# A change to a kernel

A Trainium2 kernel in raw Bass. Each change is traced through the code before it is run; then its result is given, and at the end why.

## The inputs

From the reference program:

~~~python
kernel_name = 'mk_perceiver_d4_seqx_r8_a6d029'
~~~

The reference program's inputs, by name, type and shape:

~~~text
x: float32 [32, 32, 128]
ctx_1024: float32 [32, 257, 128]
fside_Bx16xSxS2_0: float32 [32, 16, 32, 257]
mask_BxS2_bk1: bool [32, 257]
L0_xattn_Wk: float32 [128, 128]
L0_xattn_Wv: float32 [128, 128]
L0_xattn_bv: float32 [128]
L0_xattn_Wq: float32 [128, 128]
L0_xattn_bq: float32 [128]
L0_xattn_Wo: float32 [128, 128]
L0_xattn_bo: float32 [128]
L0_attn_Wq: float32 [128, 128]
L0_attn_Wk: float32 [128, 128]
L0_attn_Wv: float32 [128, 128]
L0_attn_Wg: float32 [128, 128]
L0_attn_Wo: float32 [128, 128]
L0_attn_gamma: float32 [128]
L0_attn_beta: float32 [128]
L0_ffn_Wg: float32 [128, 8]
L0_ffn_Ws1: float32 [128, 256]
L0_ffn_Ws3: float32 [128, 256]
L0_ffn_Ws2: float32 [256, 128]
L0_ffn_We1: float32 [8, 128, 256]
L0_ffn_We3: float32 [8, 128, 256]
L0_ffn_We2: float32 [8, 256, 128]
L1_xattn_Wq: float32 [128, 1024]
L1_xattn_Wkv: float32 [128, 2048]
L1_xattn_Wo: float32 [1024, 128]
L1_xattn_bo: float32 [128]
L1_attn_wq: float32 [128, 128]
L1_attn_wk: float32 [32, 128]
L1_attn_wv: float32 [32, 128]
L1_attn_wo: float32 [128, 128]
L1_ffn_gate_w: float32 [128, 4]
L1_ffn_gate_b: float32 [4]
L1_ffn_dp_w1: float32 [128, 64]
L1_ffn_dp_b1: float32 [64]
L1_ffn_dp_w2: float32 [64, 1]
L1_ffn_dp_b2: float32 [1]
L1_ffn_ew1: float32 [4, 128, 256]
L1_ffn_eb1: float32 [4, 256]
L1_ffn_ew2: float32 [4, 256, 128]
L1_ffn_eb2: float32 [4, 128]
L2_xattn_Wq: float32 [128, 128]
L2_xattn_Wk: float32 [128, 128]
L2_xattn_Wv: float32 [128, 128]
L2_xattn_Wo: float32 [128, 128]
L2_xattn_W1: float32 [512, 128]
L2_xattn_b1: float32 [512]
L2_xattn_W2: float32 [128, 512]
L2_xattn_b2: float32 [128]
L2_xattn_g1: float32 [128]
L2_xattn_be1: float32 [128]
L2_xattn_g2: float32 [128]
L2_xattn_be2: float32 [128]
L2_attn_Wq: float32 [128, 128]
L2_attn_bq: float32 [128]
L2_attn_Wk: float32 [128, 128]
L2_attn_bk: float32 [128]
L2_attn_Wv: float32 [128, 128]
L2_attn_bv: float32 [128]
L2_attn_Wo: float32 [128, 128]
L2_attn_bo: float32 [128]
L2_attn_rel_bias: float32 [32, 16]
L2_attn_W1: float32 [128, 128]
L2_attn_b1: float32 [128]
L2_attn_W2: float32 [128, 128]
L2_attn_b2: float32 [128]
L2_ffn_Wg: float32 [4, 128, 4]
L2_ffn_bg: float32 [4, 4]
L2_ffn_W1: float32 [4, 128, 512]
L2_ffn_b1: float32 [4, 512]
L2_ffn_W2: float32 [4, 512, 128]
L2_ffn_b2: float32 [4, 128]
L3_xattn_Wq: float32 [128, 128]
L3_xattn_bq: float32 [128]
L3_xattn_Wk: float32 [128, 128]
L3_xattn_bk: float32 [128]
L3_xattn_Wv: float32 [128, 128]
L3_xattn_bv: float32 [128]
L3_xattn_Wo: float32 [128, 128]
L3_xattn_bo: float32 [128]
L3_attn_W_qkv: float32 [384, 128]
L3_attn_W_proj: float32 [128, 128]
L3_attn_b_proj: float32 [128]
L3_attn_ln_gamma: float32 [128]
L3_attn_ln_beta: float32 [128]
L3_attn_spatial_centers: float32 [128, 2]
L3_ffn_U1: float32 [128, 32]
L3_ffn_V1: float32 [32, 512]
L3_ffn_b1: float32 [512]
L3_ffn_U2: float32 [512, 32]
L3_ffn_V2: float32 [32, 128]
L3_ffn_b2: float32 [128]
~~~

## The kernel

This version passes the check below. Parts that the changes do not touch are left out, as marked.

~~~python
from contextlib import ExitStack
import concourse.bass as bass
from concourse import mybir
F32 = mybir.dt.float32
I32 = mybir.dt.int32
ALU = mybir.AluOpType
ACT = mybir.ActivationFunctionType
AX = mybir.AxisListType.X
P = 128
B = 32
S = 32
NT = B * S // P
TOK = B * S
KEYS = 257
KPAD = 260
H = 16
HG = 4
DK = 8
# ... lines 19 to 39 left out
    at, spans = 0, {}
# ... lines 41 to 48 left out
ROWS = ["l0x_bo", "l0a_gamma", "l0a_beta", "l1x_bo", "l1f_b2_0", "l1f_b2_1", "l1f_b2_2", "l1f_b2_3",
# ... lines 50 to 52 left out
SMALL_L1GATE, SMALL_DPB2, SMALL_L2GATE = 0, 4, 8
# ... lines 54 to 60 left out
        self.i, self.per, self.start = None, {}, {}
# ... lines 62 to 64 left out
    def up(self, name, k=1):
        self.n[name] = self.n.get(name, 0) + k
        return self.value(name)
# ... lines 68 to 81 left out
def perceiver(nc, ctxT, ctxN, fside, mask, wpack, wrows, l1x_w, units, relb, x_in, out):
    ctx = ExitStack()
    with ctx:
# ... lines 85 to 88 left out
        X = sb("X", [P, NT, P])
        XN = sb("XN", [P, NT, P])
        XNT = sb("XNT", [P, TOK])
        Y = sb("Y", [P, NT, P])
        Z = sb("Z", [P, NT, P])
        ZT = sb("ZT", [P, TOK])
        OT = sb("OT", [P, TOK])
        ACC = sb("ACC", [P, NT, P])
        ACCB = sb("ACCB", [P, NT, P])
# ... lines 98 to 102 left out
        SM = sb("SM", [P, 1456])
# ... lines 104 to 106 left out
        PS = ctx.enter_context(nc.psum_tensor("PS", [P, 8, 512], F32))
        PSF = PS[:, :, :].rearrange("p b n -> p (b n)")
        def w(name):
            a, n = SPANS[name]
            return W[:, a:a + n]
# ... lines 112 to 117 left out
        def col(name, n=1):
            a = SPANS["cols"][0] + COLS[name]
            return W[:, a:a + n]
        def ar(a, n):
            return AR[:, a:a + n]
        ident = w("ident")
        eps_col = SM[:, 504:505]
        z_scale, z_shift = SM[:, 506:507], SM[:, 507:508]
        names = """act_ran dve_ran pool_ran
# ... lines 127 to 137 left out
            gate_mm gate_hidden gate_entropy gate_shift gate_act expert_weights
            up_ready act_half h_ready down_ready down_used
            y_w_ready y_w_taken yq_ready yq_taken ys_ready yclip yexp yu_ready yu_taken yt_ready yt_taken
            yo_ready yo_taken yl_mm yl_copied yl_turned yl_clip yl_exp yl_ready
# ... lines 142 to 148 stand in the diff
        sig = {n: ctx.enter_context(nc.semaphore(n)) for n in names}
# ... lines 150 to 208 left out
        c_max = [SM[:, a + 16 * g:a + 16 * g + 16] for a in (64, 520) for g in range(HG)]
        c_sum = [SM[:, a:a + 64] for a in (600, 664)]
        c_recT = [SM[:, 1200 + P * half:1200 + P * half + P] for half in range(2)]
# ... lines 212 to 221 stand in the diff
        c_tokens = ar(2048, 3072)
        c_pairs = ar(14336, 3072)
        staged = lambda k: c_tokens.rearrange("p (u k x) -> p k u x", u=H, k=3)[:, k]
        pair_part = lambda k: c_pairs.rearrange("p (c k m) -> p k m c", c=H, k=3)[:, k]
        def to_pairs(u):
            return (c_pairs[DK * u:DK * u + DK, :].rearrange("i (c y) -> i c y", c=H),
# ... lines 228 to 236 left out
        f_w = SM[:, 128:200].rearrange("p (t e) -> p t e", t=NT)
        g_l = SM[:, 200:264]
        g_e = SM[:, 264:328]
        g_m = SM[:, 328:336]
        g_k = SM[:, 336:344]
        g_rank = SM[:, 344:408]
        g_a = ar(4096, 512)
        g_b = ar(4608, 512)
        g_h = ar(5120, TOK)
        g_z = SM[:, 408:480].rearrange("p (j t) -> p j t", j=9)
        LAYERS_FF = {
# ... lines 248 to 356 left out
        def _(pe):
# ... lines 358 to 369 left out
            def keep_clock(k, times, cols=512):
                for _ in range(times):
                    pe.matmul(PS[:, k, 0:cols], ident, W[:, 0:cols], start=True, stop=True, skip_group_check=True)
            def half_taken(hh):
                name = ("turned_a", "turned_d")[hh]
                pe.wait_ge(sig[name], seen.up(name))
            def x_written(hh, k):
                pe.wait_ge(sig[("x_half_a", "x_half_d")[hh]], k)
# ... lines 378 to 398 left out
                def up(q, hh, first=False):
                    if hh == 0:
                        pe.wait_ge(sig[f"unit_landed{q}"], seen.up(f"unit_landed{q}", 16))
                    for c in range(2):
                        if not first:
                            pe.wait_ge(sig["h_ready"], seen.up("h_ready"))
                        m = pe.matmul(bank(2 * c), WB[:, q, 128 * c:128 * c + 128],
                                      src[:, 512 * hh:512 * hh + 512], start=True, stop=True)
                        if gated:
                            m = pe.matmul(bank(2 * c + 1), WB[:, q, UNIT + 128 * c:UNIT + 128 * c + 128],
                                          src[:, 512 * hh:512 * hh + 512], start=True, stop=True)
                        m.then_inc(sig["up_ready"], 1)
# ... lines 411 to 529 left out
            def carry_half(hh, src):
                pe.matmul(bank(6 + hh), ident, flat(src)[:, 512 * hh:512 * hh + 512], start=True, stop=False,
                          skip_group_check=True)
# ... lines 533 to 594 left out
            keep_clock(2, 2)
            turn(XN)
            x_written(0, 2)
            for t in range(NT):
                if t % 4 == 0:
                    half_taken(t // 4)
# ... lines 601 to 607 stand in the diff
            def y_q(c, j):
# ... lines 609 to 626 left out
            def y_l(first):
                if not first:
                    pe.wait_ge(sig["yl_clip"], seen.up("yl_clip"))
                for k in range(4):
                    m = pe.matmul(PS[32 * k:32 * k + 32, 3, :], c_lastT,
                                  y_Q[:, k, :, :].rearrange("p h n -> p (h n)"), start=True, stop=True,
                                  skip_group_check=True)
# ... lines 634 to 740 left out
            def c_weigh(u):
# ... lines 742 to 745 left out
                for i in range(16):
                    tt, b = i // 4, i % 4
                    for v in (u, u + 1):
                        g = v % 4
                        at = P * (16 * half + i) + 32 * g
                        m = pe.matmul(PS[32 * g:32 * g + 32, 4 * half, 32 * i:32 * i + 32], c_vb[:, at:at + 32],
                                      c_pt[v][:, P * tt + 32 * b:P * tt + 32 * b + 32], start=True, stop=True,
                                      skip_group_check=True)
# ... lines 754 to 768 left out
            def fill(hh, src):
                pe.matmul(bank(6 + hh), ident, flat(src)[:, 512 * hh:512 * hh + 512], start=True, stop=False,
                          skip_group_check=True)
# ... lines 772 to 776 left out
            def self_attention(q, k, v, o, wrote, causal, bias=None):
# ... lines 778 to 781 left out
                first, second = (0, 1), (2, 3)
# ... lines 783 to 825 left out
                if bias:
                    pe.wait_ge(sig["bias_ready"], bias)
# ... lines 828 to 837 left out
                project_half(1, w(o))
# ... lines 839 to 846 stand in the diff
                    c_values(6 + half, 2, c_v[:, 512 * half:512 * half + 512])
                taken("ck_taken", "ck_taken_d", "bias_taken_r")
                c_scores(0, (0, 1), query)
                c_scores(0, (2, 3), query)
                taken("ck_taken_p", "pair_q")
                c_scores(1, (0, 1), query)
                taken("cv_taken", "cv_taken")
# ... lines 854 to 872 left out
            pe.wait_ge(sig["w_l1"], 16)
# ... lines 874 to 897 stand in the diff
                def x_keys(k, first=False):
# ... lines 899 to 925 left out
                def x_pv(k, first=False, last=False):
# ... lines 927 to 934 left out
                    for g in range(HG):
                        pe.matmul(PS[32 * g:32 * g + 32, 1, 384:448], sel,
                                  x_m[q][:, g, :, :].rearrange("p a f -> p (a f)"), start=True, stop=True,
                                  skip_group_check=True)
                    for c in range(2):
                        for g in range(HG):
                            m = pe.matmul(PS[32 * g:32 * g + 32, 1, 256:384], x_v[k][:, c, 32 * g:32 * g + 32],
                                          x_pt[:, c, P * g:P * g + P], start=(c == 0), stop=(c == 1),
                                          skip_group_check=True)
# ... lines 944 to 981 left out
                if bias:
                    pe.wait_ge(sig["bias_ready"], bias)
                carry(src)
                pe.wait_ge(sig["x_out"], seen.up("x_out", B if biased else B + 1))
            pe.wait_ge(sig["w_l2"], 16)
            turn(XN)
            wide(2, w("l2x_q"), XNT, True).then_inc(sig["xq_mm"], 1)
            cross("l2x_k", "l2x_v", True, XN)
            project(OT, w("l2x_o"))
            keep_clock(2, 1)
            turn(Z)
            ff("l2x", ZT)
            keep_clock(2, 9)
            seen.up("norm_act", 4)
            seen.up("norm_ready", 4)
            turn(XN)
            pe.wait_ge(sig["acc_ready"], 1)
# ... lines 999 to 1009 left out
            pe.wait_ge(sig["pair_out_pool"], 16 * (H - 11))
# ... lines 1011 to 1018 left out
            def hidden(hh):
                name = ("lin_taken", "lin_taken_d")[hh]
                pe.wait_ge(sig[name], seen.up(name))
# ... lines 1022 to 1025 left out
            def moe_round(r):
                turn(XN) if r == 0 else turn(ACC, "down_used")
                src = XNT if r == 0 else ZT
                def gates():
# ... lines 1030 to 1059 left out
        def _(act):
            seen = Tally(act)
            def f(o, i, fn=ACT.Identity, **k):
                return act.activation(o, i, fn, **k)
            def prepare(fn):
                f(SM[:, 592:593], ident[:, 0:1], fn).then_inc(sig["act_ran"], 1)
                act.wait_ge(sig["act_ran"], seen.up("act_ran"))
# ... lines 1067 to 1084 left out
            def turned(dst, then=None, carried=False, **affine):
# ... lines 1086 to 1089 left out
                if carried:
                    act.copy(flat(X)[:, 0:512], PS[:, 6, :]).then_inc(sig["x_half_a"], 1)
# ... lines 1092 to 1098 stand in the diff
                    if gated:
                        for c in range(2):
                            act.wait_ge(sig["up_ready"], seen.up("up_ready"))
                            if not landed:
                                act.wait_ge(sig["h_ready"], seen.up("h_ready"))
                            f(f_s[c], PS[:, 2 * c, :], fn).then_inc(sig["act_half"], 1)
                            act.wait_ge(sig["act_half"], seen.up("act_half"))
                        return
                    for c in range(2):
                        act.wait_ge(sig["up_ready"], seen.up("up_ready"))
                        if c == 0 and not landed:
                            act.wait_ge(sig["down_ready"], seen.up("down_ready"))
                        f(f_h[hh][:, c, :], PS[:, 2 * c, :], fn,
# ... lines 1112 to 1117 stand in the diff
                trips = (nu - 2) // 2
                if trips > 0:
                    def body(i):
                        for q in (1, 0):
                            for hh in range(2):
                                half(q, hh)
                    per = {"up_ready": 8, "act_half": 8, "h_ready": 8} if gated else \
                        {"up_ready": 8, "h_ready": 8, "down_ready": 4}
                    seen.loop(trips, per, body)
                half(1, 0)
                half(1, 1)
                if nu % 2:
                    half(0, 0)
                    half(0, 1)
                if gated:
                    seen.up("h_ready", 2)
                    seen.up("down_ready", 2 * nu)
                else:
                    seen.up("down_ready", 2)
# ... lines 1137 to 1188 left out
            for hh in range(2):
# ... lines 1190 to 1192 left out
                f(le[:, t4, :], PS[:, b4, 0:256], ACT.Exp).then_inc(sig["act_ran"], 1)
# ... lines 1194 to 1199 left out
            def weight_products(m_out):
                dst, scale = ((y_A, float(DH1) ** -0.5), (y_M, 1.0))[m_out]
                for k in range(4):
                    act.wait_ge(sig["y_w_ready"], seen.up("y_w_ready"))
                    f(dst[:, 4 * k:4 * k + 4, :], PS[:, 2 + k, :].rearrange("p (h n) -> p h n", h=4),
                      scale=scale).then_inc(sig["y_w_taken"], 1)
# ... lines 1206 to 1209 left out
            turned(ZT[:, :])
            norm(carried_tile, XN)
            turned(XNT[:, :], ACT.Sigmoid, True)
# ... lines 1213 to 1218 stand in the diff
            def y_q(j, first):
# ... lines 1220 to 1222 left out
                act.copy(y_Q[:, :, 4 * j:4 * j + 4, :],
# ... lines 1224 to 1226 left out
            def y_exp(k, first):
# ... lines 1228 to 1231 left out
                f(y_P[q], y_C, ACT.Exp).then_inc(sig["yexp"], 1)
                act.wait_ge(sig["yexp"], seen.up("yexp"))
            def y_last_copy():
                act.wait_ge(sig["yl_mm"], seen.up("yl_mm"))
                act.copy(y_S, PS[:, 3, :]).then_inc(sig["yl_copied"], 1)
                act.wait_ge(sig["yl_copied"], seen.up("yl_copied"))
            def y_last_exp(first):
# ... lines 1239 to 1241 left out
                f(y_pl, y_lc, ACT.Exp).then_inc(sig["yl_exp"], 1)
# ... lines 1243 to 1300 left out
            def self_attention(scale, second_norm=False):
# ... lines 1302 to 1310 left out
                for half in range(2):
# ... lines 1312 to 1316 left out
                    f(c_q[:, 512 * half:512 * half + 512], PS[:, 4, :], scale=scale).then_inc(sig["cq_taken"], 1)
                    act.wait_ge(sig["cq_taken"], seen.up("cq_taken"))
                    if not half:
                        act.wait_ge(sig["ck_ready"], seen.up("ck_ready", 2))
                        c_keys(5, 16, 16, (0, 1))
                for hh, name in enumerate(("x_half_a", "x_half_d")):
                    act.copy(flat(X)[:, 512 * hh:512 * hh + 512], PS[:, 6 + hh, :]).then_inc(sig[name], 1)
# ... lines 1324 to 1341 left out
                c_weighed(1)
# ... lines 1343 to 1361 stand in the diff
                    f(x_k[k % 2], PS[:, 0, 0:KEYS], bias=col(bk) if bk else 0.0).then_inc(sig["xk_taken"], 1)
                    act.wait_ge(sig["xk_taken"], seen.up("xk_taken"))
                def x_turned(first=False):
# ... lines 1365 to 1367 left out
                    act.copy(x_pt[:, :, 0:256], PS[:, 6, :].rearrange("p (c n) -> p c n", c=2))\
# ... lines 1369 to 1371 left out
                def x_exp(q, g):
                    if g % 2 == 0:
                        act.wait_ge(sig["xmax"], seen.up("xmax"))
                    src, scale = (PS[:, 2 + g, 0:KEYS], 1.0) if bk else (x_s[q][:, g, :], -1.0)
# ... lines 1376 to 1394 left out
            turned(XNT[:, :], ACT.Exp)
            cross(None)
            norm(carried_tile, Z)
            turned(ZT[:, :], LAYERS_FF["l2x"][1], scale=z_scale, bias=z_shift)
            ff("l2x")
            norm(tile_of(ACC), Z)
            norm(tile_of(X), XN)
            turned(XNT[:, :], ACT.Exp)
            act.wait_ge(sig["lin_ready"], seen.up("lin_ready"))
            for k in (0, 2):
                if k:
                    act.wait_ge(sig["lin_ready"], seen.up("lin_ready", 2))
                f(staged(k), PSF[:, TOK + TOK * k:2 * TOK + TOK * k].rearrange("p (u x) -> p u x", u=H),
                  bias=col("l2a_b" + "qkv"[k])).then_inc(sig["pair_staged"], 1)
                act.wait_ge(sig["pair_staged"], seen.up("pair_staged"))
            act.wait_ge(sig["pair_staged_d"], 1)
# ... lines 1411 to 1418 stand in the diff
            for h in (0, 1):
                name = "ck_taken" if h else "act_ran"
                f(dst[:, h], of, scale=w("mask4")[:, h:h + 1]).then_inc(sig[name], 1)
                act.wait_ge(sig[name], seen.up(name))
            act.copy(c_q[:, 512:1024].rearrange("p (m c) -> p m c", c=H), pair_part(0)[:, 32:64, :])                .then_inc(sig["pair_q"], 1)
# ... lines 1424 to 1432 left out
            act.wait_ge(sig["c_out"], 4)
# ... lines 1434 to 1439 left out
            f(OT[:, 0:512], PS[:, 2, :], bias=col("l2a_b1")).then_inc(sig["lin_taken"], 1)
# ... lines 1441 to 1443 left out
            def gate_exp():
                act.wait_ge(sig["gate_shift"], seen.up("gate_shift"))
                f(g_e[:, 0:32], g_e[:, 0:32], ACT.Exp).then_inc(sig["gate_act"], 1)
# ... lines 1447 to 1467 left out
        def _(dve):
            seen = Tally(dve)
            def tt(o, a, b, op):
                return dve.tensor_tensor(o, a, b, op)
# ... lines 1472 to 1509 left out
            def turned(dst, carried=False, g=None, b=None):
# ... lines 1511 to 1516 left out
                dve.wait_ge(sig["turned_d"], seen.up("turned_d"))
# ... lines 1518 to 1534 stand in the diff
                dve.wait_ge(sig["dve_ran"], seen.up("dve_ran"))
                rk = g_rank[:, 0:NT * E]
                dve.tensor_reduce(rk, g_a[:, 0:pairs].rearrange("p (m j) -> p m j", j=E), AX, ALU.add)\
                    .then_inc(sig["dve_ran"], 1)
                dve.wait_ge(sig["dve_ran"], seen.up("dve_ran"))
            def share(E, weights):
                rk = g_rank[:, 0:NT * E].rearrange("p (t e) -> p t e", t=NT)
                we = weights[:, 0:NT * E].rearrange("p (t e) -> p t e", t=NT)
                tt(rk, rk, we, ALU.mult).then_inc(sig["dve_ran"], 1)
                dve.wait_ge(sig["dve_ran"], seen.up("dve_ran"))
                dve.tensor_reduce(g_m, rk, AX, ALU.add).then_inc(sig["dve_ran"], 1)
                dve.wait_ge(sig["dve_ran"], seen.up("dve_ran"))
                dve.reciprocal(g_m, g_m).then_inc(sig["dve_ran"], 1)
                dve.wait_ge(sig["dve_ran"], seen.up("dve_ran"))
                tt(f_w[:, :, 0:E], rk, g_m.unsqueeze(2).broadcast_to([P, NT, E]), ALU.mult)\
                    .then_inc(sig["expert_weights"], 1)
                dve.wait_ge(sig["expert_weights"], seen.up("expert_weights"))
            def softmax_gates():
                gl = g_l[:, 0:32].rearrange("p (t e) -> p t e", t=NT)
                ge = g_e[:, 0:32].rearrange("p (t e) -> p t e", t=NT)
                dve.tensor_reduce(g_m, gl, AX, ALU.max).then_inc(sig["dve_ran"], 1)
# ... lines 1556 to 1562 stand in the diff
                    for c in range(2):
                        dve.wait_ge(sig["act_half"], seen.up("act_half"))
                        tt(f_h[hh][:, c, :], PS[:, 2 * c + 1, :], f_s[c], ALU.mult).then_inc(sig["h_ready"], 1)
                        dve.wait_ge(sig["h_ready"], seen.up("h_ready"))
                def add(e, hh):
                    dve.wait_ge(sig["down_ready"], seen.up("down_ready"))
                    for t in range(4):
                        y = PS[:, 4 + hh, 128 * t:128 * t + 128]
                        a = into[:, 4 * hh + t, :]
                        if weighed:
                            ins = dve.scalar_tensor_tensor(out=a, in0=y, scalar=f_w[:, 4 * hh + t, bass.ds(e, 1)],
                                                           in1=a, op0=ALU.mult, op1=ALU.add)
                        else:
                            ins = tt(a, y, a, ALU.add)
                        name = "down_used" if t == 3 else "dve_ran"
                        ins.then_inc(sig[name], 1)
                        seen.up(name)
                        if t == 3:
                            dve.wait_ge(sig[name], seen.up(name, 0))
                def last_unit(e):
# ... lines 1583 to 1587 left out
                    stats(tile_of(into), range(4, NT))
                    moments(1)
                def unit(e):
                    for hh in range(2):
                        hidden(1 - hh)
# ... lines 1593 to 1599 stand in the diff
                    hidden(1)
                    last_unit(7)
                else:
                    per = {"down_ready": 4, "down_used": 4, "dve_ran": 12}
                    if layer == "l2f":
# ... lines 1605 to 1713 left out
                dve.tensor_scalar(lq[:, t4, :], PS[:, b4, 0:256], 0.0, None, ALU.max).then_inc(sig["dve_ran"], 1)
# ... lines 1715 to 1725 left out
            dve.tensor_reduce(r1, qk.rearrange("p (m d) -> p m d", d=DK), AX, ALU.add).then_inc(sig["dve_ran"], 1)
# ... lines 1727 to 1731 left out
            dve.tensor_reduce(r2, qs.rearrange("p (m d) -> p m d", d=DK), AX, ALU.add).then_inc(sig["dve_ran"], 1)
            dve.wait_ge(sig["dve_ran"], seen.up("dve_ran"))
            dve.tensor_scalar(r2, r2, 1e-6, None, ALU.add).then_inc(sig["dve_ran"], 1)
# ... lines 1735 to 1739 left out
            tt(lv.rearrange("p (m d) -> p m d", d=DK), lv.rearrange("p (m d) -> p m d", d=DK),
                   r1.unsqueeze(2).broadcast_to([P, 128, DK]), ALU.mult).then_inc(sig["dve_ran"], 1)
# ... lines 1742 to 1744 left out
            for hh in range(2):
# ... lines 1746 to 1748 left out
                tt(flat(Z)[:, s], flat(Z)[:, s], flat(ACC)[:, s], ALU.mult).then_inc(sig["dve_ran"], 1)
                dve.wait_ge(sig["dve_ran"], seen.up("dve_ran"))
                tt(flat(Z)[:, s], flat(Z)[:, s], flat(ACCB)[:, s], ALU.add).then_inc(sig["stream_ready"], 1)
                dve.wait_ge(sig["stream_ready"], seen.up("stream_ready"))
            turned(ZT[:, :])
            layernorm(carried_tile, XN, True)
            turned(XNT[:, :], True)
            seen.up("gate_mm")
# ... lines 1757 to 1772 stand in the diff
            dve.tensor_scalar(y_hi, MK[:, :, :], 10.0, -5.0, ALU.mult, ALU.add).then_inc(sig["dve_ran"], 1)
# ... lines 1774 to 1785 left out
            def y_last_clip(c):
                dve.wait_ge(sig["yl_turned"], seen.up("yl_turned"))
                own = PS[:, 3, :].rearrange("p (g m) -> p g m", g=HG)
# ... lines 1789 to 1832 left out
                dve.tensor_reduce(c_max[u], src, AX, ALU.max).then_inc(sig["dve_ran"], 1)
# ... lines 1834 to 1860 left out
            def c_values(k):
                for half in range(2):
                    dve.wait_ge(sig["cv_ready"], seen.up("cv_ready"))
                    dve.transpose(c_vc[:, 512 * half:512 * half + 512], PS[:, k + half, :]).then_inc(sig["cv_taken"], 1)
                    dve.wait_ge(sig["cv_taken"], seen.up("cv_taken"))
            def attend(pairs=False, then=None):
                if not pairs:
                    dve.wait_ge(sig["ck_ready"], seen.up("ck_ready", 2))
# ... lines 1869 to 1887 left out
            turned(XNT[:, :])
# ... lines 1889 to 1899 stand in the diff
            dve.wait_ge(sig["dve_ran"], seen.up("dve_ran"))
# ... lines 1901 to 1908 stand in the diff
            dve.wait_ge(sig["dve_ran"], seen.up("dve_ran"))
            dve.tensor_scalar(z(0), z(0), 0.0, 1.0, ALU.max, ALU.min).then_inc(sig["dve_ran"], 1)
            dve.wait_ge(sig["dve_ran"], seen.up("dve_ran"))
# ... lines 1912 to 1936 stand in the diff
            def take_queries(bq):
                dve.wait_ge(sig["xq_mm"], seen.up("xq_mm"))
                scale = float(DK) ** -0.5
                if bq:
                    ins = dve.tensor_scalar(x_q, PSF[:, 1024:2048], col(bq), scale, ALU.add, ALU.mult)
# ... lines 1942 to 1945 left out
            def cross(biased, bv):
                dve.wait_ge(sig["vlast_ready"], seen.up("vlast_ready"))
                if biased:
                    dve.tensor_copy(z_scale, PS[:, 7, P:P + 1]).then_inc(sig["dve_ran"], 1)
                    dve.tensor_copy(z_shift, PS[:, 7, 2 * P:2 * P + 1]).then_inc(sig["dve_ran"], 1)
# ... lines 1951 to 1983 left out
                def x_tail(b, q, first=False):
# ... lines 1985 to 1987 left out
                    m4 = w("mask4").unsqueeze(2).broadcast_to([P, 4, 32])
# ... lines 1989 to 2057 left out
            dve.tensor_copy(c_q[:, 0:512].rearrange("p (m c) -> p m c", c=H), pair_part(0)[:, 0:32, :])                .then_inc(sig["dve_ran"], 1)
# ... lines 2059 to 2089 left out
            dve.tensor_copy(flat(ACC), flat(XN)).then_inc(sig["dve_ran"], 1)
            dve.wait_ge(sig["dve_ran"], seen.up("dve_ran"))
            for r in range(4):
# ... lines 2093 to 2095 left out
                gb = small[:, SMALL_L2GATE + 4 * r:SMALL_L2GATE + 4 * r + 4].unsqueeze(1).broadcast_to([P, NT, 4])
# ... lines 2097 to 2101 left out
                dve.tensor_scalar(g_rank[:, 0:32], g_rank[:, 0:32], 2.0, None, ALU.is_lt).then_inc(sig["dve_ran"], 1)
# ... lines 2103 to 2107 left out
                into = X if r == 3 else ACC
# ... lines 2109 to 2138 left out
        def _(pool):
# ... lines 2140 to 2143 left out
            for j in range(4):
                src = ctxN[:, 2 * P:KEYS, 0:P].rearrange("(s j) o f -> j (o s) f", j=4)[j:j + 1]
                pool.dma_start(l0_last[32 * j:32 * j + 32], src.broadcast_to([32, L0X_STEPS, P]))\
                    .then_inc(sig["relb_landed"], 16)
            def bias(name):
# ... lines 2149 to 2157 left out
            pool.wait_ge(sig["relb_landed"], 64)
            for g in ("l0", "l1", "l2", "l3"):
                a, cols = SPANS["group_" + g]
                if g == "l1":
                    pool.dma_start(RB[:, 1:, :], wrows[:, 1:, :].rearrange("a r n -> (a) r n")
                                   .broadcast_to([P, len(ROWS) - 1, P])).then_inc(sig["rows_landed"], 16)
                    pool.dma_start(MK[:, 0:2, :], mask[0:2 * P, :].rearrange("(c p) b -> p c b", c=2))\
                        .then_inc(sig["mask_landed"], 16)
                    pool.dma_start(MK[:, 2, :], mask[2 * P:KEYS, :].broadcast_to([P, B]))\
# ... lines 2167 to 2173 stand in the diff
            pool.dma_start(ar(8192, 4096), l1x_w).then_inc(sig["l1x_w_landed"], 16)
            pool.wait_ge(sig["l0a_gate"], 1)
            for dst, name in ((ACC, "l0a_gamma"), (ACCB, "l0a_beta")):
                pool.tensor_tensor(dst[:, :, :], ar(5120, 1024).rearrange("p (t n) -> p t n", t=NT), rows_t(name),
# ... lines 2178 to 2205 stand in the diff
            for k, of in enumerate((w("l1a_v"), w("l3a_v"), ident)):
                pool.tensor_copy(VW[:, k, :].rearrange("p (h g d) -> p h g d", h=4, g=HG),
                                 of.rearrange("p (g h d) -> p h g d", g=HG, h=4))\
                    .then_inc(sig["c_select" if k == 2 else "pool_ran"], 1)
                seen.up("c_select" if k == 2 else "pool_ran")
# ... lines 2211 to 2227 left out
            def spread_values():
                for tt in range(4):
                    pool.tensor_copy(c_select[0:64, P * tt:P * tt + P].rearrange("p (g h d) -> p g h d", g=HG, h=4),
                                     ident[0:64, 0:64].rearrange("p (g t h) -> p g t h", g=HG, t=4)[:, :, tt]
                                     .unsqueeze(3).broadcast_to([64, HG, 4, DK]))                        .then_inc(sig["c_select" if tt == 3 else "pool_ran"], 1)
                    seen.up("c_select" if tt == 3 else "pool_ran")
                each = w("head_mask")[:, 0:32].rearrange("p (h d) -> p h d", h=4).unsqueeze(1).broadcast_to([P, 64, 4, DK])
                for half in range(2):
                    pool.wait_ge(sig["cv_taken"], seen.up("cv_taken"))
                    of = c_vc[:, 512 * half:512 * half + 512].rearrange("p (m d) -> p m d", d=DK)
                    pool.tensor_tensor(c_vb[:, 2048 * half:2048 * half + 2048].rearrange("p (m h d) -> p m h d", h=4, d=DK),
                                       of.unsqueeze(2).broadcast_to([P, 64, 4, DK]), each, ALU.mult)\
# ... lines 2240 to 2247 stand in the diff
                    we = f_w[:, :, e:e + 1].broadcast_to([P, NT, P])
                    dst = ACCB if e == 0 else Z
                    pool.tensor_tensor(dst[:, :, :], rows_t(name), we, ALU.mult).then_inc(sig["pool_ran"], 1)
                    pool.wait_ge(sig["pool_ran"], seen.up("pool_ran"))
                    if e:
                        ins = pool.tensor_tensor(ACCB[:, :, :], ACCB[:, :, :], Z[:, :, :], ALU.add)
# ... lines 2254 to 2284 left out
                    pool.tensor_tensor(x_u[:, 2, :], x_u[:, 0, :], x_u[:, 1, :], ALU.add).then_inc(sig["pool_ran"], 1)
# ... lines 2286 to 2377 left out
        at, n = SPANS[name]
# ... lines 2379 to 2390 left out
    for E in (8, 4):
# ... lines 2392 to 2416 left out
    put("onehot", np.tile(one_hot_buckets().reshape(32, 1024), (4, 1)))
# ... lines 2418 to 2424 left out
        at = SPANS["cols"][0] + COLS[name]
# ... lines 2426 to 2447 left out
    small = rows[0, ROWS.index("small")]
# ... lines 2449 to 2457 left out
    def unit(i, w1, w3, b1, w2):
        units[i, :w1.shape[0], 0:UNIT] = w1
        if w3 is not None:
            units[i, :, UNIT:2 * UNIT] = w3
        if b1 is not None:
            units[i, :, 3 * UNIT:] = b1.reshape(2, P).T
        for c in range(2):
            units[i, :, 2 * UNIT + P * c:2 * UNIT + P * c + w2.shape[1]] = w2[P * c:P * c + P]
# ... lines 2466 to 2498 left out
    tiles = lambda t: t.rearrange("(t p) d -> p t d", p=P)
# ... lines 2500 to 2513 left out
~~~

## The check

Each version is built for the chip and then run in the instruction-level simulator with its race detector on. The run must end, and the outputs must be finite and agree with the reference within bounds. A version can fail by a data race, a semaphore race, a deadlock, NaN or inf, wrong values, a read of memory that it has not written, or a refusal by the build. The simulator fills memory that was never written with NaN and refuses most reads of bytes that still belong to an earlier tile.

## Change 1, to the kernel above

~~~diff
--- before.py
+++ after.py
@@ -142,7 +142,7 @@
             xq_mm xq_ready xk_ready xk_taken xv_ready xv_taken xqb xs_ready xmax xexp
             xsum_spread xpt_ready xpt_a xpt_d
             xu_ready xt_ready x_out last_landed last_turned last_taken vlast_ready vlast_taken
-            ck_ready ck_taken ck_taken_d ck_taken_p cq_ready cq_taken cq_taken_d cv_ready cv_taken c_vb_ready
+            ck_ready ck_taken ck_taken_d ck_taken_p cq_ready cq_taken cv_ready cv_taken c_vb_ready
             c_scores c_shift c_exp c_rec c_turned c_pt_taken c_values c_un_taken c_spread c_rec_turned c_rec_taken c_select c_out
             second_var second_std second_root
             pair_staged pair_staged_d pair_v pair_q pair_landed pair_out_landed pair_out_pool bias_turned bias_taken_r""".split()
@@ -212,10 +212,7 @@
         c_select = ACCB[:, 4:8, :].rearrange("p t n -> p (t n)")
         c_rt = ACCB[:, 0:4, :].rearrange("p t n -> p (t n)")
         r_table = Y[:, 0:4, :].rearrange("p t n -> p (t n)")
-        r_raw = Y[:, 4:8, :].rearrange("p t n -> p (t n)")
-        r_rows = ACC[:, :, :].rearrange("p t n -> p (t n)").rearrange("p (k u) -> p k u", k=32)
-        r_by_bucket = ACCB[:, 0, :].rearrange("p (m k) -> p m k", m=4)
-        r_small = ACCB[:, 1, 0:32]
+        r_hot = OT[:, :]
         second = SM[:, 728:736]
         x_shift = Y[:, 0, :]
         c_v = ar(10240, TOK)
@@ -601,7 +598,7 @@
                 m = pe.matmul(PS[:, 6, 8 * t:8 * t + 8], XNT[:, P * t:P * t + P], w("l0f_gate"),
                               start=True, stop=True)
             m.then_inc(sig["gate_mm"], 1)
-            ff("l0f", XNT, lambda: keep_clock(5, 5), second=True)
+            ff("l0f", XNT, second=True)
             keep_clock(2, 2)
             turn(XN)
             half_taken(0)
@@ -839,8 +836,22 @@
                 keep_clock(2, 1)
             def pair_attention():
                 query = lambda n: c_q[:, 32 * n:32 * n + 32]
+                pe.wait_ge(sig["relb_landed"], 128)
+                for c in range(8):
+                    m = pe.transpose(PS[:, c // 4, P * (c % 4):P * (c % 4) + P], w("onehot")[:, P * c:P * c + P], ident)
+                m.then_inc(sig["bias_turned"], 1)
+                pe.wait_ge(sig["bias_taken_r"], seen.up("bias_taken_r"))
+                for c in range(8):
+                    for u in range(4):
+                        r = slice(32 * u, 32 * u + 32)
+                        for j in range(4):
+                            out = PS[32 * j:32 * j + 32, 0, 0:P].rearrange("p (m u) -> p u m", m=4)
+                            m = pe.matmul(out[:, 4 * c + u], r_hot[r, P * c:P * c + 32], Y[r, 4, 0:H].rearrange("p (m j) -> p j m", j=4)[:, j],
+                                          start=True, stop=True, skip_group_check=True)
+                m.then_inc(sig["bias_turned"], 1)
+                pe.wait_ge(sig["bias_taken_r"], seen.up("bias_taken_r"))
                 for tt in range(4):
-                    m = pe.transpose(PS[:, 0, P * tt:P * tt + P], r_table[:, P * tt:P * tt + P], ident)
+                    m = pe.transpose(PS[:, 1, P * tt:P * tt + P], r_table[:, P * tt:P * tt + P], ident)
                 m.then_inc(sig["bias_turned"], 1)
                 for half in range(2):
                     pe.wait_ge(sig["pair_v"], half + 1)
@@ -874,24 +885,23 @@
             taken("c_select")
             self_attention("l1a_q", "l1a_k", 0, "l1a_o", 3, True)
             turn(XN)
-            x_written(0, 4)
-            for t in range(NT):
-                if t % 4 == 0:
-                    half_taken(t // 4)
-                m = pe.matmul(PS[:, 6, 4 * t:4 * t + 4], XNT[:, P * t:P * t + P], w("l1f_gate"),
-                              start=True, stop=True)
-            for hh in range(2):
-                m = pe.matmul(PS[0:64, 2 + hh, :], w("l1f_dp1"), XNT[:, 512 * hh:512 * hh + 512],
-                              start=True, stop=True)
-            m.then_inc(sig["gate_mm"], 1)
-            keep_clock(4, 1)
-            pe.wait_ge(sig["gate_hidden"], seen.up("gate_hidden"))
-            x_written(1, 4)
-            for t in range(NT):
-                m = pe.matmul(PS[:, 7, t:t + 1], g_h[0:64, P * t:P * t + P], w("l1f_dp2")[0:64, :],
-                              start=True, stop=True)
-            m.then_inc(sig["gate_mm"], 1)
-            ff("l1f", XNT, lambda: keep_clock(5, 3), second=True)
+            def l1_gates():
+                for hh in range(2):
+                    m = pe.matmul(PS[0:64, 1 + 2 * hh, :], w("l1f_dp1"), XNT[:, 512 * hh:512 * hh + 512],
+                                  start=True, stop=True)
+                m.then_inc(sig["gate_mm"], 1)
+                x_written(0, 4)
+                for t in range(NT):
+                    m = pe.matmul(PS[:, 6, 4 * t:4 * t + 4], XNT[:, P * t:P * t + P], w("l1f_gate"),
+                                  start=True, stop=True)
+                m.then_inc(sig["gate_mm"], 1)
+                pe.wait_ge(sig["gate_hidden"], seen.up("gate_hidden"))
+                x_written(1, 4)
+                for t in range(NT):
+                    m = pe.matmul(PS[:, 7, t:t + 1], g_h[0:64, P * t:P * t + P], w("l1f_dp2")[0:64, :],
+                                  start=True, stop=True)
+                m.then_inc(sig["gate_mm"], 1)
+            ff("l1f", XNT, l1_gates)
             keep_clock(2, 2)
             def cross(kname, vname, biased, src, bias=None):
                 sel = w("head_mask")[:, 0:32]
@@ -1092,7 +1102,7 @@
                     act.wait_ge(sig["x_half_a"], seen.up("x_half_a"))
                 if then:
                     prepare(then)
-            def ff(layer, gates=None):
+            def ff(layer, gates=None, first_gates=None):
                 gated, fn, _ = LAYERS_FF[layer]
                 nu = FF_UNITS[layer][1]
                 def half(q, hh, landed=False):
@@ -1112,6 +1122,8 @@
                                  bias=WB[:, q, 3 * UNIT + c:3 * UNIT + c + 1]).then_inc(sig["h_ready"], 1)
                         act.wait_ge(sig["h_ready"], seen.up("h_ready"))
                 half(0, 0, True)
+                if first_gates:
+                    first_gates()
                 half(0, 1, not gated)
                 if gates:
                     gates()
@@ -1213,6 +1225,7 @@
             act.wait_ge(sig["gate_mm"], seen.up("gate_mm"))
             f(g_e, PS[:, 6, 0:64], ACT.Sigmoid).then_inc(sig["gate_act"], 1)
             act.wait_ge(sig["gate_act"], seen.up("gate_act"))
+            prepare(LAYERS_FF["l0f"][1])
             ff("l0f")
             norm(tile_of(X), XN)
             turned(XNT[:, :], ACT.Exp)
@@ -1343,19 +1356,21 @@
             self_attention(float(DK) ** -0.5)
             norm(carried_tile, XN)
             turned(XNT[:, :], ACT.Exp, True)
-            act.wait_ge(sig["gate_mm"], seen.up("gate_mm"))
-            f(g_h[0:64, :], PSF[0:64, 1024:2048], ACT.Relu, bias=col("l1f_dpb1")[0:64, :])\
-                .then_inc(sig["gate_hidden"], 1)
-            act.wait_ge(sig["gate_hidden"], seen.up("gate_hidden"))
-            act.wait_ge(sig["gate_entropy"], seen.up("gate_entropy"))
-            f(g_z[:, 2, :], g_z[:, 1, :], ACT.Exp, scale=-1.0).then_inc(sig["gate_act"], 1)
-            act.wait_ge(sig["gate_act"], seen.up("gate_act"))
-            f(g_z[:, 3, :], g_z[:, 2, :], ACT.Ln, bias=SM[:, 500:501]).then_inc(sig["gate_act"], 1)
-            act.wait_ge(sig["gate_act"], seen.up("gate_act"))
-            act.wait_ge(sig["gate_shift"], seen.up("gate_shift"))
-            f(g_e[:, 0:32], g_e[:, 0:32], ACT.Exp).then_inc(sig["gate_act"], 1)
-            act.wait_ge(sig["gate_act"], seen.up("gate_act"))
-            ff("l1f")
+            def l1_gate_hidden():
+                act.wait_ge(sig["gate_mm"], seen.up("gate_mm"))
+                f(g_h[0:64, :].rearrange("p (k n) -> p k n", k=2),
+                  PSF[0:64, 512:2560].rearrange("p (k n) -> p k n", k=2)[:, :, 0:512], ACT.Relu,
+                  bias=col("l1f_dpb1")[0:64, :]).then_inc(sig["gate_hidden"], 1)
+                act.wait_ge(sig["gate_hidden"], seen.up("gate_hidden"))
+                act.wait_ge(sig["gate_shift"], seen.up("gate_shift"))
+                f(g_e[:, 0:32], g_e[:, 0:32], ACT.Exp).then_inc(sig["gate_act"], 1)
+                act.wait_ge(sig["gate_entropy"], seen.up("gate_entropy"))
+                f(g_z[:, 2, :], g_z[:, 1, :], ACT.Exp, scale=-1.0).then_inc(sig["gate_act"], 1)
+                act.wait_ge(sig["gate_act"], seen.up("gate_act", 2))
+            def l1_gate_log():
+                f(g_z[:, 3, :], g_z[:, 2, :], ACT.Ln, bias=SM[:, 500:501]).then_inc(sig["gate_act"], 1)
+                act.wait_ge(sig["gate_act"], seen.up("gate_act"))
+            ff("l1f", l1_gate_log, l1_gate_hidden)
             def cross(bk):
                 def x_keys(k):
                     act.wait_ge(sig["xk_ready"], seen.up("xk_ready"))
@@ -1411,8 +1426,14 @@
             for u in range(0, H, 2):
                 act.dma_start(*to_pairs(u)).then_inc(sig["pair_landed"], 16)
             act.wait_ge(sig["bias_turned"], 1)
-            act.copy(c_rt, PS[:, 0, :]).then_inc(sig["bias_taken_r"], 1)
-            act.wait_ge(sig["bias_taken_r"], 1)
+            act.copy(r_hot, PSF[:, 0:1024]).then_inc(sig["bias_taken_r"], 1)
+            act.wait_ge(sig["bias_turned"], 2)
+            act.copy(r_table.rearrange("p (m h k) -> p m h k", m=4, h=4),
+                     PS[:, 0, 0:P].rearrange("p (m k) -> p m k", m=4).unsqueeze(2).broadcast_to([P, 4, 4, 32]))\
+                .then_inc(sig["bias_taken_r"], 1)
+            act.wait_ge(sig["bias_turned"], 3)
+            act.copy(c_rt, PS[:, 1, :]).then_inc(sig["bias_taken_r"], 1)
+            act.wait_ge(sig["bias_taken_r"], 3)
             act.wait_ge(sig["pair_landed"], 16 * H)
             dst = c_kb[:, 0:2048].rearrange("p (n h m c) -> p h n m c", n=16, h=4, m=2)
             of = pair_part(1)[:, 0:32, :].rearrange("p (n m) c -> p n m c", m=2)
@@ -1518,17 +1539,20 @@
                 if carried:
                     dve.tensor_copy(flat(X)[:, 512:1024], PS[:, 7, :]).then_inc(sig["x_half_d"], 1)
                     dve.wait_ge(sig["x_half_d"], seen.up("x_half_d"))
-            def rank_gates(E, low):
+            def rank_gates(E, low, part=None):
                 pairs = NT * E * E
                 v = lambda a: a[:, 0:pairs].rearrange("p (t e j) -> p t e j", t=NT, e=E)
                 gl = g_l[:, 0:NT * E].rearrange("p (t e) -> p t e", t=NT)
                 other = gl.unsqueeze(2).broadcast_to([P, NT, E, E])
                 own = gl.unsqueeze(3).broadcast_to([P, NT, E, E])
                 lw = low.rearrange("p (e j) -> p e j", e=E).unsqueeze(1).broadcast_to([P, NT, E, E])
-                tt(v(g_a), other, own, ALU.is_equal).then_inc(sig["dve_ran"], 1)
-                dve.wait_ge(sig["dve_ran"], seen.up("dve_ran"))
-                tt(v(g_a), v(g_a), lw, ALU.mult).then_inc(sig["dve_ran"], 1)
-                dve.wait_ge(sig["dve_ran"], seen.up("dve_ran"))
+                if part != 1:
+                    tt(v(g_a), other, own, ALU.is_equal).then_inc(sig["dve_ran"], 1)
+                    dve.wait_ge(sig["dve_ran"], seen.up("dve_ran"))
+                    tt(v(g_a), v(g_a), lw, ALU.mult).then_inc(sig["dve_ran"], 1)
+                    dve.wait_ge(sig["dve_ran"], seen.up("dve_ran"))
+                if part == 0:
+                    return
                 tt(v(g_b), other, own, ALU.is_gt).then_inc(sig["dve_ran"], 1)
                 dve.wait_ge(sig["dve_ran"], seen.up("dve_ran"))
                 tt(v(g_a), v(g_a), v(g_b), ALU.add).then_inc(sig["dve_ran"], 1)
@@ -1556,7 +1580,7 @@
                 dve.wait_ge(sig["dve_ran"], seen.up("dve_ran"))
                 tt(ge, gl, g_m.unsqueeze(2).broadcast_to([P, NT, 4]), ALU.subtract).then_inc(sig["gate_shift"], 1)
                 dve.wait_ge(sig["gate_shift"], seen.up("gate_shift"))
-            def ff(layer, into=ACC, middle=None):
+            def ff(layer, into=ACC, middle=None, gates=None):
                 gated, _, weighed = LAYERS_FF[layer]
                 u0, nu = FF_UNITS[layer]
                 def hidden(hh):
@@ -1593,7 +1617,12 @@
                         add(e, hh)
                 if gated:
                     hidden(0)
-                    unit(8)
+                    gates[0]()
+                    hidden(1)
+                    gates[1]()
+                    add(8, 0)
+                    hidden(0)
+                    add(8, 1)
                     seen.loop(3, {"act_half": 8, "h_ready": 8, "down_ready": 4, "down_used": 4, "dve_ran": 12},
                            lambda i: (unit(i * 2), unit(i * 2 + 1)))
                     unit(6)
@@ -1757,16 +1786,17 @@
             dve.wait_ge(sig["gate_act"], seen.up("gate_act"))
             dve.tensor_copy(g_l, g_e).then_inc(sig["dve_ran"], 1)
             dve.wait_ge(sig["dve_ran"], seen.up("dve_ran"))
-            rank_gates(8, w("rank_low8"))
-            dve.tensor_scalar(g_rank, g_rank, 2.0, None, ALU.is_lt).then_inc(sig["dve_ran"], 1)
-            dve.wait_ge(sig["dve_ran"], seen.up("dve_ran"))
-            share(8, g_e)
-            dve.tensor_scalar(f_w[:, :, 0:8], f_w[:, :, 0:8], 1.0 / 3.0, None, ALU.mult).then_inc(sig["dve_ran"], 1)
-            dve.wait_ge(sig["dve_ran"], seen.up("dve_ran"))
             dve.memset(f_w[:, :, 8:9], 1.0 / 3.0).then_inc(sig["dve_ran"], 1)
             dve.wait_ge(sig["dve_ran"], seen.up("dve_ran"))
-            dve.wait_ge(sig["x_half_a"], 2)
-            ff("l0f", into=X)
+            rank_gates(8, w("rank_low8"), 0)
+            def l0_shares():
+                dve.tensor_scalar(g_rank, g_rank, 2.0, None, ALU.is_lt).then_inc(sig["dve_ran"], 1)
+                dve.wait_ge(sig["dve_ran"], seen.up("dve_ran"))
+                share(8, g_e)
+                dve.tensor_scalar(f_w[:, :, 0:8], f_w[:, :, 0:8], 1.0 / 3.0, None, ALU.mult).then_inc(sig["dve_ran"], 1)
+                dve.wait_ge(sig["dve_ran"], seen.up("dve_ran"))
+                dve.wait_ge(sig["x_half_a"], 2)
+            ff("l0f", into=X, gates=(lambda: rank_gates(8, w("rank_low8"), 1), l0_shares))
             second_tiles(tile_of(X), XN)
             turned(XNT[:, :])
             dve.wait_ge(sig["mask_landed"], seen.up("mask_landed", 32))
@@ -1889,11 +1919,17 @@
             attend()
             layernorm(carried_tile, XN, True)
             turned(XNT[:, :], True)
-            dve.wait_ge(sig["gate_mm"], seen.up("gate_mm", 2))
-            ps = PS[:, 7, 0:NT]
             small = row("small")
             z = lambda j: g_z[:, j, :]
-            dve.tensor_scalar(z(0), ps, small[:, SMALL_DPB2:SMALL_DPB2 + 1], None, ALU.add)\
+            dve.wait_ge(sig["gate_mm"], seen.up("gate_mm", 2))
+            gb = small[:, SMALL_L1GATE:SMALL_L1GATE + 4].unsqueeze(1).broadcast_to([P, NT, 4])
+            tt(g_l[:, 0:32].rearrange("p (t e) -> p t e", t=NT),
+                   PS[:, 6, 0:32].rearrange("p (t e) -> p t e", t=NT), gb, ALU.add).then_inc(sig["dve_ran"], 1)
+            dve.wait_ge(sig["dve_ran"], seen.up("dve_ran"))
+            softmax_gates()
+            rank_gates(4, w("rank_low4"), 0)
+            dve.wait_ge(sig["gate_mm"], seen.up("gate_mm"))
+            dve.tensor_scalar(z(0), PS[:, 7, 0:NT], small[:, SMALL_DPB2:SMALL_DPB2 + 1], None, ALU.add)\
                 .then_inc(sig["dve_ran"], 1)
             dve.wait_ge(sig["dve_ran"], seen.up("dve_ran"))
             dve.tensor_scalar(z(1), z(0), -1.0, None, ALU.mult).then_inc(sig["dve_ran"], 1)
@@ -1901,8 +1937,9 @@
             tt(z(1), z(0), z(1), ALU.max).then_inc(sig["gate_entropy"], 1)
             dve.wait_ge(sig["gate_entropy"], seen.up("gate_entropy"))
             dve.tensor_scalar(z(0), z(0), 0.0, None, ALU.max).then_inc(sig["dve_ran"], 1)
-            dve.wait_ge(sig["dve_ran"], seen.up("dve_ran"))
-            dve.wait_ge(sig["gate_act"], seen.up("gate_act", 2))
+            seen.up("dve_ran")
+            rank_gates(4, w("rank_low4"), 1)
+            dve.wait_ge(sig["gate_act"], seen.up("gate_act", 3))
             tt(z(0), z(0), z(3), ALU.add).then_inc(sig["dve_ran"], 1)
             dve.wait_ge(sig["dve_ran"], seen.up("dve_ran"))
             dve.tensor_scalar(z(0), z(0), 0.5, 1.0 / 1.5, ALU.subtract, ALU.mult).then_inc(sig["dve_ran"], 1)
@@ -1912,25 +1949,16 @@
             dve.tensor_scalar(z(0), z(0), 3.0, 1.0, ALU.mult, ALU.add).then_inc(sig["dve_ran"], 1)
             dve.wait_ge(sig["dve_ran"], seen.up("dve_ran"))
             dve.tensor_scalar(z(1), z(0), 1.5, 1.0, ALU.is_ge, ALU.add).then_inc(sig["dve_ran"], 1)
-            dve.wait_ge(sig["dve_ran"], seen.up("dve_ran"))
             dve.tensor_scalar(z(4), z(0), 2.5, None, ALU.is_gt).then_inc(sig["dve_ran"], 1)
-            dve.wait_ge(sig["dve_ran"], seen.up("dve_ran"))
+            dve.tensor_scalar(z(5), z(0), 3.5, None, ALU.is_ge).then_inc(sig["dve_ran"], 1)
+            dve.wait_ge(sig["dve_ran"], seen.up("dve_ran", 3))
             tt(z(1), z(1), z(4), ALU.add).then_inc(sig["dve_ran"], 1)
             dve.wait_ge(sig["dve_ran"], seen.up("dve_ran"))
-            dve.tensor_scalar(z(4), z(0), 3.5, None, ALU.is_ge).then_inc(sig["dve_ran"], 1)
-            dve.wait_ge(sig["dve_ran"], seen.up("dve_ran"))
-            tt(z(1), z(1), z(4), ALU.add).then_inc(sig["dve_ran"], 1)
-            dve.wait_ge(sig["dve_ran"], seen.up("dve_ran"))
-            gb = small[:, SMALL_L1GATE:SMALL_L1GATE + 4].unsqueeze(1).broadcast_to([P, NT, 4])
-            tt(g_l[:, 0:32].rearrange("p (t e) -> p t e", t=NT),
-                   PS[:, 6, 0:32].rearrange("p (t e) -> p t e", t=NT), gb, ALU.add).then_inc(sig["dve_ran"], 1)
-            dve.wait_ge(sig["dve_ran"], seen.up("dve_ran"))
-            softmax_gates()
-            rank_gates(4, w("rank_low4"))
+            tt(z(1), z(1), z(5), ALU.add).then_inc(sig["dve_ran"], 1)
+            dve.wait_ge(sig["dve_ran"], seen.up("dve_ran"))
             rk = g_rank[:, 0:32].rearrange("p (t e) -> p t e", t=NT)
             tt(rk, rk, z(1).unsqueeze(2).broadcast_to([P, NT, 4]), ALU.is_lt).then_inc(sig["dve_ran"], 1)
             dve.wait_ge(sig["dve_ran"], seen.up("dve_ran"))
-            dve.wait_ge(sig["gate_act"], seen.up("gate_act"))
             share(4, g_e)
             dve.wait_ge(sig["x_half_a"], 4)
             ff("l1f", into=X, middle=lambda: expert_biases(X))
@@ -2167,7 +2195,8 @@
                         .then_inc(sig["mask_landed"], 16)
                 pool.dma_start(W[:, a:a + cols], wpack[:, a:a + cols]).then_inc(sig["w_" + g], 16)
             for j in range(4):
-                pool.dma_start(r_raw[32 * j:32 * j + 32], relb.broadcast_to([32, 512])).then_inc(sig["relb_landed"], 16)
+                pool.dma_start(Y[32 * j:32 * j + 32, 4, 0:H], relb.rearrange("o (k e) -> (o k) e", e=H))\
+                    .then_inc(sig["relb_landed"], 16)
             pool.wait_ge(sig["w_l0"], 16)
             pool.wait_ge(sig["rows_landed"], 32)
             normed(2)
@@ -2178,28 +2207,6 @@
                                    ALU.mult).then_inc(sig["gate_scaled"], 1)
             pool.wait_ge(sig["gate_scaled"], 2)
             seen.up("expert_weights")
-            def pair_bias_table():
-                pool.wait_ge(sig["relb_landed"], 128)
-                pool.wait_ge(sig["w_l2"], 16)
-                for j in range(4):
-                    r = slice(32 * j, 32 * j + 32)
-                    pool.tensor_copy(r_by_bucket[r], r_raw[r].rearrange("p (k m j) -> p j m k", k=32, m=4)[:, j])\
-                        .then_inc(sig["pool_ran"], 1)
-                    seen.up("pool_ran")
-                pool.wait_ge(sig["pool_ran"], seen.up("pool_ran", 0))
-                hot = w("onehot").rearrange("p (k u) -> p k u", k=32)
-                for m in range(4):
-                    pool.tensor_tensor(r_rows, hot, r_by_bucket[:, m].unsqueeze(1).broadcast_to([P, 32, 32]), ALU.mult)\
-                        .then_inc(sig["pool_ran"], 1)
-                    pool.wait_ge(sig["pool_ran"], seen.up("pool_ran"))
-                    for half in (16, 8, 4, 2, 1):
-                        o = r_rows[:, :, 0:half] if half > 1 else r_small.unsqueeze(2)
-                        pool.tensor_tensor(o, r_rows[:, :, 0:half], r_rows[:, :, half:2 * half], ALU.add)\
-                            .then_inc(sig["pool_ran"], 1)
-                        pool.wait_ge(sig["pool_ran"], seen.up("pool_ran"))
-                    pool.tensor_copy(r_table[:, P * m:P * m + P].rearrange("p (h k) -> p h k", h=4),
-                                     r_small.unsqueeze(1).broadcast_to([P, 4, 32])).then_inc(sig["pool_ran"], 1)
-                    pool.wait_ge(sig["pool_ran"], seen.up("pool_ran"))
             normed(4)
             pool.wait_ge(sig["w_l1"], 16)
             pool.wait_ge(sig["w_l3"], 16)
@@ -2240,8 +2247,7 @@
                         .then_inc(sig["c_vb_ready"], 1)
                     pool.wait_ge(sig["c_vb_ready"], seen.up("c_vb_ready"))
             spread_values()
-            pool.wait_ge(sig["c_out"], seen.up("c_out", 2))
-            pair_bias_table()
+            seen.up("c_out", 2)
             def expert_bias(names):
                 pool.wait_ge(sig["expert_weights"], seen.up("expert_weights"))
                 for e, name in enumerate(names):
~~~

### Trace

1. Hunks in the diff's order.
   - Semaphore names: `cq_taken_d` is dropped.
   - Views: `r_raw`, `r_rows`, `r_by_bucket`, `r_small` go; `r_hot = OT[:, :]` comes.
   - PE l0f: the `keep_clock(5, 5)` hook goes.
   - PE `pair_attention`: onehot transposes into banks 0-1, 128 small matmuls into bank 0, table transposes moved to bank 1.
   - PE l1f: gating becomes the hook `l1_gates` (banks 1, 3, 6, 7), and `second=True` goes.
   - ACT: `ff` gains `first_gates`; a `prepare` is added before l0f; l1 gating is split in two; three `bias_taken_r` copies.
   - DVE: `rank_gates` gains `part`; gated `ff` gains `gates`; l0 and l1 gating are reordered.
   - Pool: relb lands as `[32,16]` in `Y[.,4,0:16]`; `pair_bias_table` and its waits go.

2. `cq_taken_d`: the printed lines wait on and increment only `cq_taken`. No printed user is left.

3. Table indices. `relb` is viewed as 32 buckets by 16 heads, so `Y[32j+b,4,e]` holds head e of bucket b; the old split `(k m j)` gives e = 4m+j. Onehot chunk c holds k = 4c..4c+3. Its transpose gives `r_hot[32u+b, 128c+q]` = hot for (q, 4c+u, b).
   - First trip, c=0, u=0, j=0: lhsT `[32,32]`, rhs `[32,4]` with step 4, output partitions 0-31, columns 0, 32, 64, 96.
   - Middle, c=4, u=2, j=1: partitions 64-95 in, 32-63 out, columns 18, 50, 82, 114.
   - Last, c=7, u=3, j=3: partitions 96-127 in and out, columns 31, 63, 95, 127.
   Column 32m+k thus holds bucket bias for head 4m+j. ACT spreads it as `p m h k`, the old `r_table` layout. All 128 columns of each quadrant are written, so the copy reads nothing unwritten.

4. Do the 128 `start=True` matmuls damage each other? The Trainium skill's PSUM page says such a matmul clears bits over bank × quadrant, not data. Each output gets exactly one matmul, with no accumulation across u. Values hold.

5. Are row tiles a bank conflict? Matmuls with different u use different row groups and write bank 0 in the same quadrant j. The PSUM page warns that such writes may collide on silicon, at 4 or more fp32 columns; these have exactly 4. The same quadrant recurs four instructions apart: (u, j) then (u+1, j). No wait stands between them. All are on TensorE, whose page states that matmuls start and complete in program order, yet the tiling warning is separate. Whether the simulator's detector models one engine's row tiles is not shown. This remains a real risk.

6. Handshake. PE transposes and raises `bias_turned` to 1; ACT reads banks 0-1 into `r_hot`, `bias_taken_r` 1; PE waits 1, rewrites bank 0, turned 2; ACT writes `r_table`, taken 2; PE waits 2, transposes it into bank 1, turned 3; ACT copies `c_rt`, taken 3; `taken(...,"bias_taken_r")` moves PE's tally to 3. ACT waits for 1, 2, 3. No cycle, and only one increment is in flight at a time.

7. Sources. `relb_landed` gets 4×16 from `l0_last` and 4×16 from the new DMAs, total 128; PE waits 128. The pool waited for 64 before issuing the second four. Onehot: the removed pool code waited `w_l2`, and PE waits `w_l2` before l2x. OT's last printed earlier reader is `project(OT, w("l2x_o"))` on PE, earlier in PE order than the transposes that release ACT's write. Banks 0-1 held earlier turns; the linear products occupy banks 2-7 by ACT's `PSF[:, TOK + TOK * k:...]`.

8. Lifetime of `Y[:,4,0:16]`: formerly read after l1a, now read in pair attention. Does something write it between? No printed line writes `Y[:,4:8]`; the views in lines 228-236 are left out, so this cannot be closed entirely.

9. l0f on DVE. Old: `hidden(0)`, then `unit(8)` = hidden(1), add(8,0), hidden(0), add(8,1). New has the same calls with gates between them. Part 0 leaves tie terms in `g_a`; part 1 adds `g_b` and reduces. `l0_shares` finishes `f_w` and waits `x_half_a` 2 before the first add; the `f_w[:,:,8:9]` memset is earlier. The loop still counts 4 adds × 3 = 12 `dve_ran`. ACT's `prepare` writes `SM[:,592:593]`, between 584 (end of `c_max`) and 600.

10. l1f counts. `gate_mm`: l0 gives 1, l1 gives 2, 3, 4. ACT waits 2 for the hidden products; DVE stands at 1, waits 3, then 4. `gate_act`: ACT raises three, two awaited together, then the log; DVE waits three. Bank view: `PSF[0:64,512:2560]` in two rows of 1024, first 512 of each, is banks 1 and 3. DVE calls l1f without `gates`, so l1f is ungated and its ups use banks 0 and 2 only. Bank 6 is guarded by `x_written(0, 4)`, bank 7 by `x_written(1, 4)`.

11. Who guards XNT now that `half_taken` is gone from l1? `ff("l2x", ZT)` follows `turn(Z)` with no `half_taken` and no `second`, whereas l0f takes both halves and keeps `second=True`. Dropping it for l1f therefore agrees with ff taking the halves. The place where PE's `ff` calls the hook is left out.

12. Cycle in l1f? ACT does half(0,0), then waits gate_mm 2, gate_shift and gate_entropy. PE issues hidden and gate products without ACT, then needs `gate_hidden`, which ACT gives before waiting on DVE. DVE gives `gate_shift` after value 3 and `gate_entropy` after value 4. A hook around up(0,1) needs only half(0,0)'s two `h_ready`. No printed cycle.

13. DVE scalars. The unwaited max on `z(0)` is covered by the first cumulative `dve_ran` wait in rank part 1. `z(1)` is overwritten only after the three `gate_act`, so ACT's read of it is done. `z(1)`, `z(4)`, `z(5)` only share the source `z(0)`, and three increments are awaited. `g_z` has nine rows.
   `g_h` at ar 5120 is now live while `f_h` is written; the place of `f_h` is left out.

14. Pool. `seen.up("c_out", 2)` no longer waits. The next `ACCB` write in `expert_bias` waits `expert_weights`, which DVE raises in `share(4, g_e)` after PE's l1 gate products, later than l1a's PE reads of `c_select`. Ordered.

15. Weighing: counts, layouts and handshakes close. The riskiest new access is the row-tiled writing of bank 0; its values close by `start=True, stop=True` per output and its reader by `act.wait_ge(sig["bias_turned"], 2)`, while a detector for row tiles stays possible. Left-out lifetimes of Y and `f_h` come next. The forecast is a pass.

Verdict before the run: it passes the check (chance of passing: 69 in 100).

### Result

The version failed with a data race.

~~~text
PsumBankConflict: PSUM bank conflict (core 0): PE WRITE(PS) and the earlier PE WRITE(PS) both use PSUM bank 0, partitions 0-31, and nothing orders them: the earlier instruction is PE instruction #2709 and engine PE is only synchronized with PE instructions through #2708. PSUM collision: two Tensor Engine matmuls from different row tiles (stationary operands at SBUF partitions 0 and 32, tiling mode 32x32) write the same PSUM bank quadrant (partitions 0-31 and 0-31) without ordering. The PE array runs different row tiles of one tiling mode concurrently; on trn2 this is NRT error 1004 (PSUM_COLLISION) at 4 or more fp32 columns per matmul and silently wrong sums at 1-2 columns.
Prior Instruction I-2909 :  PE Matmult wait:S[bias_taken_r]>=1 out=[dt.float32@PS_set:[[4096, 32], [32, 4]]] in=[dt.float32@Y_set+512:[[1024, 32], [4, 4]], dt.float32@OT_set:[[1024, 32], [1, 32]]] start_tensor_calc=True stop_tensor_calc=True tile_size=(32, 32) tile_position=(0, 0) 
Current Instruction I-2913 :  PE Matmult out=[dt.float32@PS_set+1:[[4096, 32], [32, 4]]] in=[dt.float32@Y_set+33280:[[1024, 32], [4, 4]], dt.float32@OT_set+32768:[[1024, 32], [1, 32]]] start_tensor_calc=True stop_tensor_calc=True tile_size=(32, 32) tile_position=(32, 0) 
~~~

## Trying a fix

Step 5 found this fault. I-2909 (c=0, u=0, j=0, `tile_position=(0, 0)`) and I-2913 (u=1, j=0, `tile_position=(32, 0)`) write bank 0, partitions 0-31. The u loop moves to the next row tile with no wait between; the patch orders the row tiles with completion waits.

~~~diff
--- before.py
+++ after.py
@@ -842,12 +842,14 @@
                 m.then_inc(sig["bias_turned"], 1)
                 pe.wait_ge(sig["bias_taken_r"], seen.up("bias_taken_r"))
-                for c in range(8):
-                    for u in range(4):
-                        r = slice(32 * u, 32 * u + 32)
+                for u in range(4):
+                    r = slice(32 * u, 32 * u + 32)
+                    for c in range(8):
                         for j in range(4):
                             out = PS[32 * j:32 * j + 32, 0, 0:P].rearrange("p (m u) -> p u m", m=4)
                             m = pe.matmul(out[:, 4 * c + u], r_hot[r, P * c:P * c + 32], Y[r, 4, 0:H].rearrange("p (m j) -> p j m", j=4)[:, j],
                                           start=True, stop=True, skip_group_check=True)
-                m.then_inc(sig["bias_turned"], 1)
+                    m.then_inc(sig["bias_turned"], 1)
+                    if u < 3:
+                        pe.wait_ge(sig["bias_turned"], u + 2)
                 pe.wait_ge(sig["bias_taken_r"], seen.up("bias_taken_r"))
                 for tt in range(4):
@@ -1428,9 +1430,9 @@
             act.wait_ge(sig["bias_turned"], 1)
             act.copy(r_hot, PSF[:, 0:1024]).then_inc(sig["bias_taken_r"], 1)
-            act.wait_ge(sig["bias_turned"], 2)
+            act.wait_ge(sig["bias_turned"], 5)
             act.copy(r_table.rearrange("p (m h k) -> p m h k", m=4, h=4),
                      PS[:, 0, 0:P].rearrange("p (m k) -> p m k", m=4).unsqueeze(2).broadcast_to([P, 4, 4, 32]))\
                 .then_inc(sig["bias_taken_r"], 1)
-            act.wait_ge(sig["bias_turned"], 3)
+            act.wait_ge(sig["bias_turned"], 6)
             act.copy(c_rt, PS[:, 1, :]).then_inc(sig["bias_taken_r"], 1)
             act.wait_ge(sig["bias_taken_r"], 3)
~~~

Each row tile's 32 matmuls finish before the next tile starts: PE waits for `bias_turned` 2, 3 and 4, ACT for 5 and then 6. The same 128 outputs are written, and each later increment follows the wait that omits it. The new risk is a left-out user of `bias_turned`, which is unlikely. Left-out lifetimes of Y and the l1f hook could still hide a second fault. The forecast is a pass. Chance of passing: 80 in 100.

The patched version passed the check.

The pass confirms that completion waits between the row tiles order the writes to bank 0; the patched version was not run on a chip. The patch cures the fault. It gives up any overlap between matmuls of different row tiles and adds three PE waits, while the on-PE table build stays. The forecast guessed at left-out users of `bias_turned` and at lifetimes of Y and the l1f hook; the run met no fault there.

## Why change 1 failed

The rule comes from the message and from the Trainium skill's PSUM page: TensorE writes from different row tiles of one tiling mode may not share a bank and quadrant unless software orders them. Before the change, Pool built the table and PE only transposed `r_table` in full 128-partition slices, so this stretch had no 32-row tiles.

A chip could raise the error too: each output has 4 fp32 columns per partition, and the PSUM page reports measured error 1004 at 4 or more. The failing version was not run on a chip.

The trace in hindsight. Step 5 found the pair, its four-instruction distance and its width of 4 columns, and rightly called it a real risk, but left it open with "Whether the simulator's detector models one engine's row tiles is not shown." It set TensorE's statement that matmuls start and complete in program order against the tiling warning as if the two balanced. The PSUM page settles that case: software must order different row tiles of one tiling mode in one bank, and the collision was measured at this width. The check names data races, so the finding should have decided the forecast.

Step 15 then closed the access with `start=True, stop=True` per output and the reader's wait on `bias_turned`. Neither orders one PE write against another. Step 4's "Values hold" covers accumulation bits only and does not cover colliding writes. The index arithmetic of step 3 holds, and the patched version keeps it: only the order of the nest and the waits differ.

To carry over. When a change slices a matmul's operands into row tiles at 32-partition or 64-partition offsets, list the row tile, bank and output quadrant of each matmul. Writes from two different row tiles of one tiling mode into one bank and quadrant need a completion wait or an explicit drain between them, or else separate banks or quadrants, since issue order on TensorE does not protect them.
